# A change to a kernel

A Trainium2 kernel in raw Bass. Each change is traced through the code before it is run; then its result is given, and at the end why.

## The inputs

From the reference program:

~~~python
kernel_name = 'mk_seq_preln_d2_jaxref_r4_53f6dd'
~~~

The reference program's inputs, by name, type and shape:

~~~text
L0_attn_x: float32 [4, 1024, 256]
L0_attn_ln_w: float32 [256]
L0_attn_ln_b: float32 [256]
L0_attn_Wi: float32 [64, 256]
L0_attn_bi: float32 [64]
L0_attn_Wf: float32 [64, 256]
L0_attn_bf: float32 [64]
L0_attn_Wz: float32 [64, 256]
L0_attn_bz: float32 [64]
L0_attn_Wo: float32 [64, 256]
L0_attn_bo: float32 [64]
L0_attn_Wp: float32 [256, 64]
L0_attn_bp: float32 [256]
L0_ffn_w12: float32 [8, 1024, 256]
L0_ffn_w3: float32 [8, 256, 512]
L0_ffn_gate_w: float32 [8, 256]
L1_attn_Q: float32 [64, 256, 16]
L1_attn_K: float32 [64, 256, 16]
L1_attn_V: float32 [64, 256, 16]
L1_attn_W: float32 [256, 64, 16]
L1_ffn_gate_w: bfloat16 [32, 256]
L1_ffn_bias: float32 [32]
L1_ffn_W1: bfloat16 [32, 256, 128]
L1_ffn_W3: bfloat16 [32, 256, 128]
L1_ffn_W2: bfloat16 [32, 128, 256]
L1_ffn_sw1: bfloat16 [128, 256]
L1_ffn_sw3: bfloat16 [128, 256]
L1_ffn_sw2: bfloat16 [256, 128]
~~~

## The kernel

This version passes the check below. Parts that the changes do not touch are left out, as marked.

~~~python
from contextlib import ExitStack
import concourse.bass as bass
from concourse import mybir
F32 = mybir.dt.float32
F32R = mybir.dt.float32r
BF16 = mybir.dt.bfloat16
I32 = mybir.dt.int32
U32 = mybir.dt.uint32
ALU = mybir.AluOpType
ACT = mybir.ActivationFunctionType
AX_X = mybir.AxisListType.X
P = 128
EPS = 1e-5
BIG = -1e30
class Steps:
    def __init__(self, eng, sem):
        self.eng, self.sem, self.base, self.n, self.i, self.per = eng, sem, 0, 0, None, 0
# ... lines 18 to 25 left out
    def done(self, ins):
        ins.then_inc(self.sem, 1)
        self.n += 1
    def sync(self):
        at = self.base + self.n
        self.eng.wait_ge(self.sem, at if self.i is None else self.i * self.per + at)
def network(nc, x_in, a_params, w12T, w3T, gate0T, wqkT, wvT, woT, swT, bias1, W1, W3, W2, out):
    B, S, D = x_in.shape
    T = B * S
# ... lines 35 to 39 left out
    NH, DQ = wqkT.shape[2], wqkT.shape[3] // 2
    N = (a_params.shape[1] - 3 * D - 4 - 2 * KD) // (4 * KD)
# ... lines 42 to 45 left out
    GT = G * P
# ... lines 47 to 52 left out
    NPAIR = NH // 2
    QT = S // P
    NC2 = S // 512
# ... lines 56 to 59 left out
    TOK, GATE = D, D + 1
    FIRST, GAP, SECOND = D + 1, D + 2, D + 3
    routed0 = nc.dram_tensor("routed0", (E0 * REGION, D + 4), F32).ap()
# ... lines 63 to 68 stand in the diff
            return ctx.enter_context(nc.sbuf_tensor(name, shape, dt))
        def sem(name):
            return ctx.enter_context(nc.semaphore(name))
        X = sb("X", [P, NT, D])
        ident = sb("ident", [P, P])
        ones = sb("ones", [P, P])
        tri = sb("tri", [P, P], BF16)
        onesb = sb("onesb", [P, P], BF16)
        identb = sb("identb", [P, P], BF16)
# ... lines 78 to 93 left out
        def place(name, shape, dt=F32):
            n = 2 if dt == BF16 else 4
            for s in shape[1:]:
                n *= s
            t = nc.alloc_sbuf_tensor_at(name, shape, dt, offset=at[0])
            at[0] += (n + 31) // 32 * 32
            assert at[0] <= arena_at + 4 * arena_size, (name, at[0] - arena_at - 4 * arena_size)
            return t
        PS = ctx.enter_context(nc.psum_tensor("PS", [P, 8, 512], F32))
# ... lines 103 to 173 left out
        BLOCKS = [(c, j) for c in range(NC2) for j in range(4 * (c + 1))]
        CHUNKS = [(t, c) for t in range(QT) for c in range(t // 4 + 1)]
        ROUND = 3
        ROUNDS = len(BLOCKS) // ROUND
        WIDTH = [512 - max(0, j * P - c * 512) for c, j in BLOCKS]
        P_SPLIT = max(sum(WIDTH[r * ROUND:(r + 1) * ROUND]) for r in range(0, ROUNDS, 2))
        P_SIZE = P_SPLIT + max(sum(WIDTH[r * ROUND:(r + 1) * ROUND]) for r in range(1, ROUNDS, 2))
        P_AT = [P_SPLIT * (m // ROUND % 2) + sum(WIDTH[m // ROUND * ROUND:m]) for m in range(len(BLOCKS))]
        ST_BANK = (4, 5, 1)
# ... lines 183 to 193 stand in the diff
        c_k1 = [place(f"c_k1_{h}", [P, S], F32R) for h in range(2)]
        c_q2 = [place(f"c_q2_{h}", [P, S], F32R) for h in range(2)]
        c_k2 = [place(f"c_k2_{h}", [P, S], F32R) for h in range(2)]
# ... lines 197 to 199 left out
        c_v = place("c_v", [P, QT, NH * DQ])
        c_vh = [place(f"c_vh_{h}", [P, QT, DQ]) for h in range(2)]
# ... lines 202 to 208 stand in the diff
        at[0] = after_tiles
        c_wqkf = place("c_wqkf", [P, KD, NH, P])
# ... lines 211 to 260 left out
        s_pass = sem("wait_passed")
# ... lines 262 to 304 left out
        s_cwo = sem("c_output_weights_loaded")
# ... lines 306 to 309 left out
        s_ctp = sem("c_xn_transposed")
        s_cxh = sem("c_xT_hi_ready")
# ... lines 312 to 320 left out
        s_cmT = sem("c_max_transposed")
        s_cm = sem("c_max_rows_ready")
        s_cT = sem("c_scoresT_ready")
        s_cP = sem("c_probs_ready")
        s_cPu = sem("c_probs_multiplied")
# ... lines 326 to 332 stand in the diff
        s_dax = sem("d_sums_started")
        s_dgt = sem("d_expert_gates_taken")
# ... lines 335 to 392 left out
        def all_rstds(dve, st, t=0, n=NT):
# ... lines 394 to 397 left out
        def apply_norm(dve, t, rows, xn_ready):
            for q in range(G):
                dve.tensor_scalar(rows[:, q, :], tile_of(t, q), means[:, bass.ds(t + q, 1)], rstds[:, bass.ds(t + q, 1)],
                                  ALU.subtract, ALU.mult).then_inc(xn_ready, 1)
        def transpose_group(pe, bank, rows):
            for k in range(KD):
                for q in range(G):
                    ins = pe.transpose(PS[:, bank + k, q * P:(q + 1) * P], rows[:, q, k * P:(k + 1) * P], ident[:, :])
            return ins
# ... lines 407 to 414 stand in the diff
                table[name] = (r, at[r] + 1)
                at[r] += 1
            return table
# ... lines 418 to 444 stand in the diff
        @block.sync
        def _(sp):
# ... lines 447 to 455 left out
            for g in range(NG):
                sp.wait_ge(s_x1, (g + 1) * G)
                sp.dma_start(acc0[g * GT:(g + 1) * GT, :].rearrange("(q p) d -> p q d", p=P), X[:, g * G:(g + 1) * G, :]).then_inc(s_xs, 16)
            sp.dma_start(acc0[T:T + P, :], zeros[:, :]).then_inc(s_xs, 16)
# ... lines 460 to 462 left out
            with sp.Fori(0, E1) as r:
                sp.dma_start(routed1[bass.ds(r * C1, C1), :].rearrange("(a p) d -> p a d", p=P), b_empty[:, :, :]).then_inc(s_dz, 16)
            with sp.Fori(0, NT + C1 // P) as r:
                sp.dma_start(acc[1][bass.ds(r * P, P), :], zeros[:, :]).then_inc(s_dax, 16)
# ... lines 467 to 469 left out
            sp.sem_inc(s_pass, 1)
            for e in range(E0):
                row = sp.value_load(b_zrowi[0:1, e:e + 1], min_val=0, max_val=E0 * REGION - P)
                sp.dma_start(routed0[bass.ds(row, P), :], b_tail[:, :]).then_inc(s_bzero, 16)
# ... lines 474 to 477 left out
            with sp.Fori(0, TILES0 // 2) as i:
                for j in range(2):
# ... lines 480 to 482 left out
                    sp.dma_start(b_xt[:, j, :], routed0[bass.ds(row, P), :]).then_inc(s_bin[j], 16)
            sp.wait_ge(s_dz, 16 * E1)
            finish_stage(sp, 2)
            def stage_weights(head, h):
                for n in range(2):
# ... lines 488 to 498 stand in the diff
                    if last < NH:
                        sp.wait_ge(s_cPu, H * len(BLOCKS) + 2 * ROUND)
                        stage_v(hp * 2 + (h + 1), 1 - h)
# ... lines 502 to 531 stand in the diff
            for h in range(2):
                sp.wait_ge(s_cw[h], B * NPAIR * 32)
            sp.dma_start(d_swb[:, :], swT).then_inc(s_dl, 16)
            sp.dma_start(d_bias[:, 0, :], bias1.rearrange("(a e) -> a e", a=1).broadcast_to([P, E1])).then_inc(s_dl, 16)
            finish_stage(sp, 3)
            def load_weights(e, q):
                sp.wait_ge(s_dec, e + 1)
                sp.wait_ge(s_dec2, e + 1)
                for n, w in enumerate((W1, W3)):
                    sp.dma_start(d_wb[:, q, n * D:(n + 1) * D].rearrange("p (k i) -> p k i", k=KD),
                                 w[bass.ds(e, 1), :, :].rearrange("e (k p) i -> p (e k) i", p=P)).then_inc(s_dw[q], 16)
                sp.dma_start(d_wb[:, q, 2 * D:3 * D], W2[bass.ds(e, 1), :, :].rearrange("e i d -> i (e d)")).then_inc(s_dw[q], 16)
            def load_rows(e, q):
                sp.wait_ge(s_det, e + 1)
                sp.wait_ge(s_dgt, e * 2 + 2)
                sp.dma_start(d_xe[:, q, :, :], routed1[bass.ds(e * C1, C1), :].rearrange("(a p) d -> p a d", p=P)).then_inc(s_dxe[q], 16)
            for q in range(EBUF):
                load_weights(q, q)
            with sp.Fori(0, NG) as g:
                sp.wait_ge(s_dsa, g * (G // 2) + (G // 2 + 1))
                sp.dma_start(acc[0][bass.ds(g * GT, GT), :].rearrange("(q p) d -> p q d", p=P), X[:, bass.ds(g * G, G), :]).then_inc(s_dax, 16)
# ... lines 553 to 569 left out
        def _(pool):
# ... lines 571 to 611 left out
            pool.sem_inc(s_pass, 1)
            pool.dma_start(c_wqkf[:, :, :, :], wqkT).then_inc(s_cl, 16)
            pool.dma_start(c_wvf[:, :, :], wvT).then_inc(s_cl, 16)
            def add_rows(n, r):
# ... lines 616 to 619 left out
                pool.sem_inc(s_pass, 1)
# ... lines 621 to 624 left out
            with pool.Fori(0, TILES0 // BY - 1) as i:
                for r in range(BY):
                    add_rows(i * BY + (r + BY), r)
# ... lines 628 to 634 stand in the diff
                                       base=0, pattern=[[1, P]], channel_multiplier=-1))
            st.sync()
            pool.sem_inc(s_cset, 1)
            def copy_k(H, h):
                pool.wait_ge(s_cqs, H * 6 + 6)
                pool.sem_inc(s_pass, 1)
                pool.tensor_copy(c_k2[h][0:DQ, :], c_k1[h][0:DQ, :].bitcast(F32)).then_inc(s_ck2, 1)
            def head_adds(b, hp, h, nxt):
                H = b * NH + hp * 2 + h
                final = isinstance(hp, int) and hp == NPAIR - 1
                for m, (c, j) in enumerate(BLOCKS):
                    off = max(0, j * P - c * 512)
                    pool.wait_ge(s_cP, H * len(BLOCKS) + (m + 1 + ROUND))
                    done, p = H * len(BLOCKS) + (m + 2 * ROUND), c_p[:, P_AT[m]:P_AT[m] + WIDTH[m]]
                    if j == 0:
                        pool.wait_ge(s_cD, H * NC2 + (c + 1))
                        pool.sem_inc(s_pass, 1)
                        if c == 0:
                            pool.tensor_copy(c_den[c][:, :], p).then_inc(s_cPa, 1)
                    elif j == 1 and c > 0:
                        pool.sem_inc(s_pass, 1)
                        pool.tensor_tensor(c_den[c][:, :], c_p[:, P_AT[m - 1]:P_AT[m - 1] + WIDTH[m - 1]], p, ALU.add).then_inc(s_cPa, 2)
# ... lines 657 to 720 left out
        def _(act):
# ... lines 722 to 729 left out
            with act.Fori(0, B // 2) as p:
# ... lines 731 to 736 left out
                for g in range(4):
                    act.wait_ge(s_agate, p * 4 + (g + 1))
                    dst = (a_lf, a_li, a_z, a_o)[g]
                    fn = (ACT.Identity, ACT.Identity, ACT.Tanh, ACT.Tanh)[g]
                    src = PS[:, 2 * (g % 2):2 * (g % 2) + 2, :].rearrange("p a n -> p (a n)")
                    act.activation(dst[:, :], src, fn, bias=a_hbo[:, 0:1] if g == 3 else a_bias[:, g:g + 1],
                                   scale=0.5 if g == 3 else 1.0).then_inc(s_agev, 1)
# ... lines 744 to 775 left out
            def take_y(n, r):
                act.wait_ge(s_by, n + 1)
                act.wait_ge(s_btk, n + 3)
                if not (isinstance(n, int) and n < BY):
                    act.wait_ge(s_bst, n * 16 - 16 * (BY - 1))
                act.sem_inc(s_pass, 1)
                act.activation(b_y[:, r, :], PS[:, 6 + r % 2, 0:D], ACT.Identity, bias=zeros[:, 0:1],
                               scale=b_wt[:, r:r + 1]).then_inc(s_bye, 1)
# ... lines 784 to 803 left out
            with act.Fori(0, NPAIR) as hp:
                act.activation(c_wqk[0][:, :, bass.ds(hp * 2, 2), :], c_wqkf[:, :, bass.ds(hp * 2, 2), :], ACT.Copy).then_inc(s_cwh, 1)
                act.activation(c_wv[0][:, :, bass.ds(hp * P, P)], c_wvf[:, :, bass.ds(hp * P, P)], ACT.Copy).then_inc(s_cwh, 1)
            act.wait_ge(s_cwl, 2 * NPAIR)
# ... lines 808 to 812 left out
            def take_xT(batch, g):
                for k in range(KD):
                    act.wait_ge(s_ctp, batch * (KD * S // GT) + (g * KD + k + 1))
                    act.activation(c_xT[0][:, k, g * GT:(g + 1) * GT], PS[:, 2 + k, :], ACT.Copy).then_inc(s_cxh, 1)
            def take_v(batch, a, table):
                for t in range(QT):
                    act.wait_ge(s_cv, batch * (2 * QT) + (a * QT + t + 1))
                    act.activation(c_v[:, t, a * 512:(a + 1) * 512], PS[:, 2 + t % 2, :], ACT.Copy).then_inc(s_turn[t % 2], 1)
                for n in (QT - 2, QT - 1):
                    r, turn = table[f"V{a * QT + n}"]
                    act.wait_ge(s_turn[r], turn + 1)
                act.sem_inc(s_cve, 1)
            def take_max(H):
# ... lines 826 to 832 stand in the diff
                dst, src = ((c_q1[h][DQ:P, cols], PS[0:DQ, 0, :]), (c_q1[h][0:DQ, cols], PS[0:DQ, 0, :]),
                            (c_k1[h][0:DQ, cols], PS[DQ:P, 0, :]))[part]
                act.activation(dst, src, ACT.Copy).then_inc(s_cqs, 1)
            def probabilities(H, m):
                skip = P if WIDTH[m] == P else 0
                act.wait_ge(s_cT, H * len(BLOCKS) + (m + 1))
                act.wait_ge(s_cPu, H * len(BLOCKS) + (m // ROUND * ROUND + ROUND))
# ... lines 840 to 881 stand in the diff
            for g in range(S // GT):
                take_xT(0, g)
            for a in range(2):
                take_v(0, a, first_turns())
# ... lines 886 to 897 left out
            def router_tanhs(g, j):
                act.wait_ge(s_dtp, g + 1)
                act.activation(d_xT[j][:, :, :].rearrange("p k t -> p (k t)"),
                               PS[:, 6:8, :].rearrange("p a n -> p (a n)"), ACT.Copy).then_inc(s_dxT, 1)
                act.wait_ge(s_dsc, g + 1)
                act.activation(d_th[j][:, :, :].rearrange("p g e -> p (g e)"), PS[:, j, 0:G * E1], ACT.Tanh, scale=0.5).then_inc(s_dth, 1)
# ... lines 904 to 923 left out
            def take_y(e, half, q, reused=True):
                act.wait_ge(s_dey, e + (EBUF + 1))
                act.wait_ge(s_dgt, e * 2 + (2 * EBUF + 2))
                if reused:
                    act.wait_ge(s_dyst[q % 2], half * 32 - 32)
                act.sem_inc(s_pass, 1)
                for a in range(C1 // P):
                    act.activation(d_y[:, q % YBUF, a, :], PS[:, 4 + q % 2, a * D:(a + 1) * D], ACT.Identity,
                                   bias=zeros[:, 0:1], scale=d_gate[:, q, a:a + 1]).then_inc(s_dye, 1)
# ... lines 933 to 963 left out
        def _(dve):
# ... lines 965 to 1193 left out
            def make_xn(batch, g):
                if g:
                    dve.wait_ge(s_ctp, batch * (KD * S // GT) + g * KD)
                for q in range(G):
                    t = batch * QT + (g * G + q)
                    dve.tensor_scalar(xn[:, q, :], tile_of(t, 0), means[:, bass.ds(t, 1)], rstds[:, bass.ds(t, 1)],
                                      ALU.subtract, ALU.mult).then_inc(s_cxn, 1)
            def low_xT(batch, g):
                for k in range(KD):
                    dve.wait_ge(s_cxh, batch * (KD * S // GT) + (g * KD + k + 1))
                    dve.tensor_tensor(c_xT[1][:, k, g * GT:(g + 1) * GT], PS[:, 2 + k, :],
                                      c_xT[0][:, k, g * GT:(g + 1) * GT].bitcast(F32), ALU.subtract).then_inc(s_turn[k], 1)
            def split_lo(H, h, c, k):
                cols = slice(c * 512, (c + 1) * 512)
                dst, rows, hi = ((c_q2[h][0:DQ, cols], slice(0, DQ), c_q1[h]), (c_k1[h][DQ:P, cols], slice(DQ, P), c_k1[h]))[k]
                dve.wait_ge(s_cqs, H * 6 + (c * 3 + k + 2))
                dve.tensor_tensor(dst, PS[rows, 0, :], hi[0:DQ, cols].bitcast(F32), ALU.subtract).then_inc(s_cks, 1)
# ... lines 1211 to 1239 stand in the diff
                pair = b * NPAIR + hp
                H = pair * 2 + h
                final = isinstance(hp, int) and hp == NPAIR - 1
# ... lines 1243 to 1281 stand in the diff
                        head_steps(b, hp, h, nxt, first, par)
                pair_steps(0, True, 0)
                with dve.Fori(0, NPAIR // 2 - 1) as i:
                    for n in range(2):
                        pair_steps(i * 2 + (n + 1), False, 1 - n)
# ... lines 1287 to 1294 stand in the diff
                dve.sem_inc(s_pass, 1)
                if nxt:
                    batch_moments(b)
            for g in range(S // GT):
# ... lines 1299 to 1311 left out
            table = first_turns()
# ... lines 1313 to 1466 left out
        def _(pe):
# ... lines 1468 to 1507 left out
            def count_before(g):
                pe.wait_ge(s_boh, g + 1)
                for q in range(G):
                    dst = PS[:, 1, q * E0:(q + 1) * E0]
# ... lines 1512 to 1578 left out
            last = TILES0 - 1
# ... lines 1580 to 1585 left out
            second_layer(last, 1, expert_of(last))
            finish_stage(pe, 2)
            pe.sem_inc(s_cPu, 2 * ROUND)
            pe.sem_inc(s_cPa, 2 * ROUND)
# ... lines 1590 to 1595 stand in the diff
            def transpose_x(batch, g, table):
                pe.wait_ge(s_cxn, batch * QT + (g + 1) * G)
                for k in range(KD):
                    r, turn = table[f"X{g * KD + k}"]
                    pe.wait_ge(s_turn[r], turn)
# ... lines 1601 to 1603 left out
            def values(batch, a, table):
                for t in range(QT):
                    r, turn = table[f"V{a * QT + t}"]
                    pe.wait_ge(s_turn[r], turn)
# ... lines 1608 to 1624 left out
            def scores(H, h, n, use):
                t, c = CHUNKS[n]
                w = min(512, (t + 1) * P - c * 512)
                if n in (0, 4):
                    pe.wait_ge(s_cks, H * 4 + (4 if n else 2))
# ... lines 1630 to 1639 stand in the diff
                skip = P if WIDTH[m] == P else 0
                q = slice(c * 512 + off - skip, (c + 1) * 512)
                n = WIDTH[m] + skip
                bank = ST_BANK[m % ROUND]
                diagonal = j * P >= c * 512
                if m == 0:
                    pe.wait_ge(s_cm, H * 16 + 16)
                    pe.wait_ge(s_ck2, H + 1)
# ... lines 1648 to 1656 stand in the diff
                if m == 0:
                    pe.wait_ge(s_cvh[h], nth * 16 + 16)
                pe.wait_ge(s_cP, H * len(BLOCKS) + (m + 1 + ROUND))
                for a in range(2):
# ... lines 1661 to 1663 left out
                    first, n = (tiles[0] - t0), len(tiles)
                    if n == 2:
                        at = P_AT[m] + first * P
                        moving = c_p[:, at:at + 3 * P].rearrange("p (n q) -> p n q", n=3)[:, 0:3:2, :]
                        dst = PS[a * DQ:(a + 1) * DQ, 6 + c, 0:256].rearrange("p (n q) -> p n q", n=2)
                    else:
                        moving = c_p[:, P_AT[m] + first * P:P_AT[m] + (first + 1) * P]
                        dst = PS[a * DQ:(a + 1) * DQ, 6 + c, P:2 * P]
                    ins = pe.matmul(dst, c_vh[h][:, j, :], moving, start=(j == 0), stop=(t0 == 2 + a))
# ... lines 1673 to 1696 stand in the diff
                        scores(H + 1, 1 - h, n, table[f"M{n}"])
                def maxima_ahead(*chunks):
                    for n in chunks * more:
                        scores(H + 2, h, n, table[f"N{n}"])
# ... lines 1701 to 1716 stand in the diff
                    transpose_x(b + 1, 0, table)
                    maxima(7, 8)
                else:
# ... lines 1720 to 1733 stand in the diff
                    projections(0, 1, 2)
# ... lines 1735 to 1742 stand in the diff
                        pe.wait_ge(s_turn[r], turn + 1)
                projections(3, 4)
                maxima_ahead(0)
                projections(5)
# ... lines 1747 to 1765 stand in the diff
                        head_products(b, hp, h, nxt, first, par)
                pair_products(0, True, 0)
                with pe.Fori(0, NPAIR // 2 - 1) as i:
                    for n in range(2):
                        pair_products(i * 2 + (n + 1), False, 1 - n)
# ... lines 1771 to 1787 stand in the diff
            for step in range(3):
                project(0, 0, 0, step)
            pe.wait_ge(s_cset, 3)
            for n in range(4):
                scores(0, 0, n, table[f"M{n}"])
            for step in range(3, 6):
                project(0, 0, 0, step)
            for step in range(3):
# ... lines 1796 to 1808 stand in the diff
            pe.wait_ge(s_cks, B * NH * 4)
            pe.wait_ge(s_dcast, 1)
# ... lines 1811 to 1830 left out
            def count_before(g):
                pe.wait_ge(s_doh, g + 1)
                for q in range(G):
                    dst = PS[:, 2, q * E1:(q + 1) * E1]
# ... lines 1835 to 1951 left out
~~~

## The check

Each version is built for the chip and then run in the instruction-level simulator with its race detector on. The run must end, and the outputs must be finite and agree with the reference within bounds. A version can fail by a data race, a semaphore race, a deadlock, NaN or inf, wrong values, a read of memory that it has not written, or a refusal by the build. The simulator fills memory that was never written with NaN and refuses most reads of bytes that still belong to an earlier tile.

## Change 1, to the kernel above

~~~diff
--- before.py
+++ after.py
@@ -63,6 +63,7 @@
     acc0 = nc.dram_tensor("acc0", (T + P, D), F32).ap()
     W_ROW = D + 1 + E1
     routed1 = nc.dram_tensor("routed1", (E1 * C1, W_ROW), F32).ap()
+    rden = nc.dram_tensor("rden", (2, S), F32).ap()
     acc = [nc.dram_tensor(f"acc1_{j}", (T + 2 * P, D), F32).ap() for j in range(2)]
     with ExitStack() as ctx:
         def sb(name, shape, dt=F32):
@@ -183,11 +184,12 @@
         at[0] = arena_at
         c_wqk = [place(f"c_wqk{n}", [P, KD, NH, P], F32R) for n in ("_hi", "_lo")]
         c_wv = [place(f"c_wv{n}", [P, KD, NH * DQ], F32R) for n in ("_hi", "_lo")]
-        c_wo = place("c_wo", [P, NPAIR, D])
+        c_wo = [place(f"c_wo_{n}", [P, D]) for n in range(2)]
         c_xT = [place(f"c_xT{n}", [P, KD, S], F32R) for n in ("_hi", "_lo")]
         c_st = [[place(f"c_st{n}_{h}", [P, KD, P], F32R) for n in ("_hi", "_lo")] for h in range(2)]
         c_maskq = place("c_maskq", [P, 512], BF16)
         c_maskk = place("c_maskk", [P, P], BF16)
+        c_pick = place("c_pick", [P, NC2, 32])
         c_mr = place("c_mr", [QT, P], F32R)
         heads_at = at[0]
         c_q1 = [place(f"c_q1_{h}", [P, S], F32R) for h in range(2)]
@@ -202,7 +204,8 @@
         c_p = place("c_p", [P, P_SIZE])
         c_den = [place(f"c_den_{c}", [P, 512]) for c in range(NC2)]
         c_max = place("c_max", [P, QT])
-        c_rden = place("c_rden", [P, 256])
+        c_rden = [place(f"c_rden_{h}", [P, P]) for h in range(2)]
+        c_rrow = place("c_rrow", [P, S])
         c_yT = [place(f"c_yT_{n}", [P, S]) for n in range(2)]
         at[0] = router_at
         c_wvf = place("c_wvf", [P, KD, NH * DQ])
@@ -326,7 +329,10 @@
         s_cPa = sem("c_probs_added")
         s_cD = sem("c_den_ready")
         s_cr = sem("c_den_inverted")
-        s_cyn = sem("c_y_normalised")
+        s_cyn = sem("c_y_taken")
+        s_crs = sem("c_inverses_stored")
+        s_crl = sem("c_inverses_spread")
+        s_cym = sem("c_y_normalised")
         s_cz = sem("c_z_ready")
         s_turn = [sem(f"c_turn_over{r}") for r in range(2)]
         s_dz = sem("d_rows_emptied")
@@ -407,8 +413,8 @@
         def finish_stage(eng, n):
             eng.drain().then_inc(stage_end, 1)
             eng.wait_ge(stage_end, 5 * n)
-        def turns(r, heads, ahead, pairs, vs, xts):
-            return heads * (len(CHUNKS) // 2 + (1 if r == 0 else 0)) + 2 * ahead + pairs * (QT // 4) + vs * QT + xts * (S // GT)
+        def turns(r, heads, ahead, zs, vs, xts):
+            return heads * (len(CHUNKS) // 2 + (1 if r == 1 else 0)) + 2 * ahead + zs + vs * QT + xts * (S // GT)
         def turn_table(order, before):
             at, table = list(before), {}
             for name, r in order:
@@ -418,27 +424,29 @@
         def head_turns(b, hp, h, nxt, first):
             final = isinstance(hp, int) and hp == NPAIR - 1
             fetch = nxt and final
-            follows, more, zs = nxt or not (final and h == 1), nxt or not final, h == 0 and not first
-            pair = b * NPAIR + hp
+            follows, more, zs = nxt or not (final and h == 1), nxt or not final, not first
             order = [(f"M{n}", n % 2) for n in (4, 5, 6)] * follows
             order += [(f"X{k}", k) for k in range(KD)] * (fetch and h == 0)
-            order += [(f"M{n}", n % 2) for n in (7, 8, 9, 10, 11)] * follows
+            order += [("M7", 1)] * follows
+            order += [(f"Z{n}", n % 2) for n in (2, 3)] * (zs and h == 1)
+            order += [(f"M{n}", n % 2) for n in (8, 9, 10, 11)] * follows
             order += [(f"X{KD + k}", k) for k in range(KD)] * (fetch and h == 0)
-            order += [("T", 0)] * follows
+            order += [("T", 1)] * follows
             order += [(f"N{n}", n % 2) for n in range(4)] * more
-            order += [(f"Z{n}", n % 2) for n in range(QT // 2)] * zs
-            return turn_table(order, [turns(r, heads=pair * 2 + (h + 1), ahead=1 if follows else 0, pairs=pair - 1 if zs else pair,
+            order += [(f"Z{n}", n % 2) for n in (0, 1)] * (zs and h == 0)
+            return turn_table(order, [turns(r, heads=(b * NPAIR + hp) * 2 + (h + 1), ahead=1 if follows else 0,
+                                            zs=b * (2 * NPAIR) if first else (b * NPAIR + hp) * 2 + (h - 2),
                                             vs=b + 1, xts=b + (2 if fetch and h else 1)) for r in range(2)])
         def batch_turns(b, nxt):
             order = [(f"V{n}", n % 2) for n in range(QT)] * nxt
             order += [(f"Z{n}", n % 2) for n in range(QT // 2)]
             order += [(f"V{QT + n}", n % 2) for n in range(QT)] * nxt
-            return turn_table(order, [turns(r, heads=b * NH + (NH + 1 if nxt else NH), ahead=1 if nxt else 0, pairs=b * NPAIR + (NPAIR - 1),
+            return turn_table(order, [turns(r, heads=b * NH + (NH + 1 if nxt else NH), ahead=1 if nxt else 0, zs=b * (2 * NPAIR) + (2 * NPAIR - 2),
                                             vs=b + 1, xts=b + (2 if nxt else 1)) for r in range(2)])
         def first_turns():
             order = [(f"X{g * KD + k}", k) for g in range(S // GT) for k in range(KD)]
             order += [(f"V{n}", n % 2) for n in range(2 * QT)]
-            order += [(f"M{n}", n % 2) for n in range(len(CHUNKS))] + [("T", 0)] + [(f"N{n}", n % 2) for n in range(4)]
+            order += [(f"M{n}", n % 2) for n in range(len(CHUNKS))] + [("T", 1)] + [(f"N{n}", n % 2) for n in range(4)]
             return turn_table(order, [0, 0])
         GP = 2 * S // GT
         BW_LOADS = E0 * KD + KH + 1
@@ -488,11 +496,20 @@
                     sp.dma_start(c_st[h][n][:, :, :].bitcast(F32), c_wqk[n][:, :, bass.ds(head, 1), :].rearrange("p k a c -> p k (a c)").bitcast(F32)).then_inc(s_cw[h], 16)
             def stage_v(head, h):
                 sp.dma_start(c_vh[h][:, :, :], c_v[:, :, bass.ds(head * DQ, DQ)]).then_inc(s_cvh[h], 16)
-            def stage_max(h, use):
+            def stage_max(H, h, use):
                 sp.wait_ge(s_turn[use[0]], use[1] + 1)
                 sp.dma_start(c_q2[h][DQ:DQ + 1, :].rearrange("a (t q) -> a t q", t=QT).bitcast(F32),
                              c_mr[:, :].bitcast(F32)).then_inc(s_cm, 16)
-            def head_operands(b, hp, h, nxt, first):
+            def stage_wo(hp, n):
+                sp.dma_start(c_wo[n][:, :], woT[:, bass.ds(hp, 1), :].rearrange("p a d -> p (a d)")).then_inc(s_cwo, 16)
+            def spread_inverses(H, h):
+                sp.wait_ge(s_cr, H + 1)
+                for c in range(NC2):
+                    sp.dma_start(rden[h:h + 1, c * 512:(c + 1) * 512].rearrange("a (g q) -> (a g) q", g=4),
+                                 c_rden[h][c:P:32, :]).then_inc(s_crs, 16)
+                sp.wait_ge(s_crs, H * 32 + 32)
+                sp.dma_start(c_rrow[h * DQ:(h + 1) * DQ, :], rden[h:h + 1, :].broadcast_to([DQ, S])).then_inc(s_crl, 16)
+            def head_operands(b, hp, h, nxt, first, par):
                 H = b * NH + hp * 2 + h
                 last = hp * 2 + h + 1 if isinstance(hp, int) else 0
                 if nxt or last < NH:
@@ -502,30 +519,38 @@
                     if nxt or last + 2 < NH:
                         sp.wait_ge(s_cqk, H * NC2 + 2 * NC2)
                         stage_weights(hp * 2 + (h + 3) if last + 2 < NH else last + 2 - NH, 1 - h)
-                    stage_max(1 - h, head_turns(b, hp, h, nxt, first)["T"])
+                if h == 1 or not first:
+                    spread_inverses(H - 1, 1 - h)
+                if nxt or last < NH:
+                    stage_max(H + 1, 1 - h, head_turns(b, hp, h, nxt, first)["T"])
+                if h == 1 and (nxt or last < NH):
+                    sp.wait_ge(s_cz, (b * NPAIR + hp) * (QT // 2) + QT)
+                    stage_wo(hp + 1 if last < NH else 0, 1 - par)
             def batch_operands(b, nxt):
-                def pair_operands(hp, first):
+                def pair_operands(hp, first, par):
                     for h in range(2):
-                        head_operands(b, hp, h, nxt, first)
+                        head_operands(b, hp, h, nxt, first, par)
                 sp.wait_ge(s_cve, b * 2 + 1)
                 stage_v(0, 0)
                 sp.wait_ge(s_cve, b * 2 + 2)
                 sp.sem_inc(s_pass, 1)
-                pair_operands(0, True)
-                with sp.Fori(0, NPAIR - 3) as i:
-                    pair_operands(i + 1, False)
-                for hp in (NPAIR - 2, NPAIR - 1):
-                    pair_operands(hp, False)
+                pair_operands(0, True, 0)
+                with sp.Fori(0, NPAIR // 2 - 2) as i:
+                    for n in range(2):
+                        pair_operands(i * 2 + (n + 1), False, 1 - n)
+                for hp in (NPAIR - 3, NPAIR - 2, NPAIR - 1):
+                    pair_operands(hp, False, hp % 2)
+                spread_inverses(b * NH + (NH - 1), 1)
             sp.wait_ge(s_bst, 16 * TILES0)
             for g in range(NG):
                 sp.dma_start(X[:, g * G:(g + 1) * G, :], acc0[g * GT:(g + 1) * GT, :].rearrange("(q p) d -> p q d", p=P)).then_inc(s_x[g], 16)
-            sp.dma_start(c_wo[:, :, :], woT).then_inc(s_cwo, 16)
+            stage_wo(0, 0)
             sp.wait_ge(s_cwl, 2 * NPAIR)
             for h in range(2):
                 stage_weights(h, h)
             sp.wait_ge(s_cqk, NC2)
             stage_weights(2, 0)
-            stage_max(0, first_turns()["T"])
+            stage_max(0, 0, first_turns()["T"])
             with sp.Fori(0, B - 1) as b:
                 batch_operands(b, True)
             batch_operands(B - 1, False)
@@ -628,7 +653,10 @@
             finish_stage(pool, 2)
             st.done(pool.memset(c_maskq[:, :], 0.0))
             st.done(pool.memset(c_maskk[:, :], 0.0))
-            st.sync()
+            st.done(pool.memset(c_pick[:, :, :], 0.0))
+            st.sync()
+            for c in range(NC2):
+                st.done(pool.memset(c_pick[:, c, :].rearrange("p (n s) -> p n s", s=NC2)[:, :, c], 1.0))
             st.done(pool.affine_select(out=c_maskq[:, 512 - P:512], in_=c_maskq[:, 512 - P:512], compare_op=ALU.is_ge, fill=1.0,
                                        base=0, pattern=[[-1, P]], channel_multiplier=1))
             st.done(pool.affine_select(out=c_maskk[:, :], in_=c_maskk[:, :], compare_op=ALU.is_ge, fill=1.0,
@@ -826,7 +854,15 @@
                 act.wait_ge(s_cmT, H + 1)
                 if not (isinstance(H, int) and H == 0):
                     act.wait_ge(s_cm, H * 16)
-                act.activation(c_mr[:, :], PS[0:QT, 2, 0:P], ACT.Copy, scale=-1.0).then_inc(s_turn[0], 1)
+                act.activation(c_mr[:, :], PS[0:QT, 3, 0:P], ACT.Copy, scale=-1.0).then_inc(s_turn[1], 1)
+            def take_y(H, pair, h, c, yT):
+                act.wait_ge(s_cPu, H * len(BLOCKS) + (2 * ROUND + (4, len(BLOCKS))[c]))
+                if h == 0 and c == 0:
+                    act.wait_ge(s_cz, pair * (QT // 2) + QT // 2)
+                for a in range(2):
+                    dst = yT[h * DQ:(h + 1) * DQ, c * 512:(c + 1) * 512].rearrange("p (n a q) -> p n a q", n=2, a=2)[:, :, a, :]
+                    act.activation(dst, PS[a * DQ:(a + 1) * DQ, 6 + c, 0:256].rearrange("p (n q) -> p n q", n=2),
+                                   ACT.Copy).then_inc(s_cyn, 1)
             def split_hi(H, h, c, part):
                 cols = slice(c * 512, (c + 1) * 512)
                 act.wait_ge(s_cqk, H * NC2 + (c + 1))
@@ -840,42 +876,52 @@
                 act.wait_ge(s_cPa, H * len(BLOCKS) + (m // ROUND * ROUND + ROUND))
                 act.activation(c_p[:, P_AT[m]:P_AT[m] + WIDTH[m]], PS[:, ST_BANK[m % ROUND], skip:skip + WIDTH[m]], ACT.Exp,
                                scale=ATT_SCALE).then_inc(s_cP, 1)
-            def head_exps(b, hp, h, nxt):
-                H = b * NH + hp * 2 + h
+            def head_exps(b, hp, h, nxt, first, par):
+                pair = b * NPAIR + hp
+                H = pair * 2 + h
                 final = isinstance(hp, int) and hp == NPAIR - 1
                 fetch = nxt and final and h == 0
                 follows, more = nxt or not (final and h == 1), nxt or not final
-                for m in (3, 4, 5):
+                def splits_hi(c, *parts):
+                    for part in parts * more:
+                        split_hi(H + 2, h, c, part)
+                probabilities(H, 3)
+                if h == 1 or not first:
+                    take_y(H - 1, pair + (h - 1), 1 - h, 1, c_yT[par if h else 1 - par])
+                for m in (4, 5):
                     probabilities(H, m)
                 if fetch:
                     take_xT(b + 1, 0)
-                for m in (6, 7, 8):
+                else:
+                    splits_hi(0, 0, 1)
+                for m in (6, 7):
                     probabilities(H, m)
+                if not fetch:
+                    splits_hi(0, 2)
+                probabilities(H, 8)
                 if fetch:
                     take_xT(b + 1, 1)
-                if more:
-                    for part in range(3):
-                        split_hi(H + 2, h, 0, part)
+                    splits_hi(0, 0, 1, 2)
+                take_y(H, pair, h, 0, c_yT[par])
                 probabilities(H, 9)
                 if follows:
                     take_max(H + 1)
                 for m in (10, 11):
                     probabilities(H, m)
-                if more:
-                    for part in range(3):
-                        split_hi(H + 2, h, 1, part)
+                splits_hi(1, 0, 1, 2)
                 if follows:
                     for m in (0, 1, 2):
                         probabilities(H + 1, m)
             def batch_exps(b, nxt):
-                def pair_exps(hp):
+                def pair_exps(hp, first, par):
                     for h in range(2):
-                        head_exps(b, hp, h, nxt)
-                pair_exps(0)
+                        head_exps(b, hp, h, nxt, first, par)
+                pair_exps(0, True, 0)
                 with act.Fori(0, NPAIR // 2 - 1) as i:
                     for n in range(2):
-                        pair_exps(i * 2 + (n + 1))
-                pair_exps(NPAIR - 1)
+                        pair_exps(i * 2 + (n + 1), False, 1 - n)
+                pair_exps(NPAIR - 1, False, 1)
+                take_y(b * NH + (NH - 1), b * NPAIR + (NPAIR - 1), 1, 1, c_yT[1])
                 if nxt:
                     for a in range(2):
                         take_v(b + 1, a, batch_turns(b, nxt))
@@ -1211,29 +1257,27 @@
             def maximum(H, n, table, name):
                 t, c = CHUNKS[n]
                 w = min(512, (t + 1) * P - c * 512)
-                dst = c_max[:, t:t + 1]
+                dst, src = c_max[:, t:t + 1], PS[:, 2 + n % 2, 0:w]
                 dve.wait_ge(s_cS, H * len(CHUNKS) + (n + 1))
                 if (t + 1) * P > (c + 1) * 512:
-                    dve.tensor_reduce(dst, PS[:, 2 + n % 2, 0:w], AX_X, ALU.max).then_inc(s_turn[n % 2], 1)
+                    dve.tensor_reduce(dst, src, AX_X, ALU.max).then_inc(s_turn[n % 2], 1)
                     return
                 if c:
                     r, turn = table[f"{name}{n - 1}"]
                     dve.wait_ge(s_turn[r], turn + 1)
                 dve.sem_inc(s_pass, 1)
-                dve.tensor_tensor_reduce(PS[:, 2 + n % 2, 0:w], PS[:, 2 + n % 2, 0:w], c_maskq[:, 512 - w:512], 1.0,
-                                         dst if c else BIG, ALU.add, ALU.max, dst).then_inc(s_turn[n % 2], 1)
-            def normalise_y(H, h, c, yT):
-                dve.wait_ge(s_cD, H * NC2 + (c + 1 + NC2))
-                dve.wait_ge(s_cyn, H * (2 * NC2) + (2 * c + 2 * NC2))
-                dve.reciprocal(c_rden[:, :], PS[:, 6 + c, 256:512]).then_inc(s_cr, 1)
-                dve.wait_ge(s_cr, H * NC2 + (c + 1))
-                for a in range(2):
-                    dst = yT[h * DQ:(h + 1) * DQ, c * 512:(c + 1) * 512].rearrange("p (n a q) -> p n a q", n=2, a=2)[:, :, a, :]
-                    dve.tensor_tensor(dst, PS[a * DQ:(a + 1) * DQ, 6 + c, 0:256].rearrange("p (n q) -> p n q", n=2),
-                                      c_rden[a * DQ:(a + 1) * DQ, :].rearrange("p (n q) -> p n q", n=2), ALU.mult).then_inc(s_cyn, 1)
-            def add_z(b, pair):
-                for n in range(QT // 2):
-                    dve.wait_ge(s_cz, pair * (QT // 2) + (n + 1))
+                dve.tensor_tensor_reduce(src, src, c_maskq[:, 512 - w:512], 1.0, dst if c else BIG, ALU.add, ALU.max, dst).then_inc(s_turn[n % 2], 1)
+            def invert(H, h):
+                dve.wait_ge(s_cD, H * NC2 + 2 * NC2)
+                dve.reciprocal(c_rden[h][:, :], PS[:, 6, 256:384]).then_inc(s_cr, 1)
+            def normalise_y(pair, yT):
+                dve.wait_ge(s_cyn, pair * (4 * NC2) + 6 * NC2)
+                dve.wait_ge(s_crl, pair * 32 + 32)
+                dve.sem_inc(s_pass, 1)
+                dve.tensor_tensor(yT[:, :], yT[:, :], c_rrow[:, :], ALU.mult).then_inc(s_cym, 1)
+            def add_z(b, pair, units):
+                for n in units:
+                    dve.wait_ge(s_cz, pair * (QT // 2) + (n + 1 + QT))
                     x = X[:, bass.ds(b * QT + 2 * n, 2), :].rearrange("p a d -> p (a d)")
                     dve.scalar_tensor_tensor(x, PS[:, 2 + n % 2, :], Z_SCALE, x, ALU.mult, ALU.add).then_inc(s_turn[n % 2], 1)
             def head_steps(b, hp, h, nxt, first, par):
@@ -1243,39 +1287,48 @@
                 fetch = nxt and final and h == 0
                 follows, more = nxt or not (final and h == 1), nxt or not final
                 table = head_turns(b, hp, h, nxt, first)
+                def maxima(*chunks):
+                    for n in chunks * follows:
+                        maximum(H + 1, n, table, "M")
+                def maxima_ahead(*chunks):
+                    for n in chunks * more:
+                        maximum(H + 2, n, table, "N")
                 if fetch:
                     for r in range(2):
                         dve.wait_ge(s_cvh[r], b * (16 * NPAIR) + 16 * NPAIR)
                     dve.sem_inc(s_pass, 1)
                     make_xn(b + 1, 0)
-                if follows:
-                    for n in (4, 5, 6):
-                        maximum(H + 1, n, table, "M")
+                maxima(4, 5)
+                if h == 1 or not first:
+                    invert(H - 1, 1 - h)
+                maxima(6)
                 if fetch:
                     low_xT(b + 1, 0)
-                if follows:
-                    for n in (7, 8):
-                        maximum(H + 1, n, table, "M")
+                maxima(7)
+                if h == 1 and not first:
+                    add_z(b, pair - 1, (2, 3))
+                maxima(8)
                 if fetch:
                     make_xn(b + 1, 1)
-                if h == 1 or not first:
-                    normalise_y(H - 1, 1 - h, 1, c_yT[par if h else 1 - par])
-                if follows:
-                    for n in (9, 10, 11):
-                        maximum(H + 1, n, table, "M")
-                if fetch:
+                    maxima(9, 10, 11)
                     low_xT(b + 1, 1)
-                if more:
                     for k in range(2):
                         split_lo(H + 2, h, 0, k)
-                    for n in range(4):
-                        maximum(H + 2, n, table, "N")
-                normalise_y(H, h, 0, c_yT[par])
-                if more:
-                    for k in range(2):
-                        split_lo(H + 2, h, 1, k)
+                else:
+                    maxima(9)
+                    for k in range(2 * more):
+                        split_lo(H + 2, h, 0, k)
+                        maxima(10 + k)
+                    if not more:
+                        maxima(10, 11)
+                maxima_ahead(0, 1)
                 if h == 0 and not first:
-                    add_z(b, pair - 1)
+                    normalise_y(pair - 1, c_yT[1 - par])
+                maxima_ahead(2, 3)
+                for k in range(2 * more):
+                    split_lo(H + 2, h, 1, k)
+                if h == 0 and not first:
+                    add_z(b, pair - 1, (0, 1))
             def batch_steps(b, nxt):
                 def pair_steps(hp, first, par):
                     for h in range(2):
@@ -1287,8 +1340,9 @@
                 pair_steps(NPAIR - 1, False, 1)
                 if not nxt:
                     all_rstds(dve, st, 0, NT - QT)
-                normalise_y(b * NH + (NH - 1), 1, 1, c_yT[1])
-                add_z(b, b * NPAIR + (NPAIR - 1))
+                invert(b * NH + (NH - 1), 1)
+                normalise_y(b * NPAIR + (NPAIR - 1), c_yT[1])
+                add_z(b, b * NPAIR + (NPAIR - 1), range(QT // 2))
                 for n in (QT // 2 - 2, QT // 2 - 1):
                     r, turn = batch_turns(b, nxt)[f"Z{n}"]
                     dve.wait_ge(s_turn[r], turn + 1)
@@ -1590,6 +1644,7 @@
             pe.sem_inc(s_cP, ROUND)
             pe.sem_inc(s_cyn, 2 * NC2)
             pe.sem_inc(s_cD, NC2)
+            pe.sem_inc(s_cz, QT)
             for r in range(2):
                 pe.sem_inc(s_turn[r], 1)
             parts = ((0, 0), (1, 0), (0, 1))
@@ -1630,10 +1685,10 @@
                 pe.wait_ge(s_turn[use[0]], use[1])
                 pe.matmul(PS[:, 2 + n % 2, 0:max(w, 256)], c_q1[h][:, t * P:(t + 1) * P], c_k1[h][:, c * 512:c * 512 + max(w, 256)],
                           start=True, stop=True).then_inc(s_cS, 1)
-            def transpose_max(H, use, last):
-                for r, turn in (use, (last[0], last[1] + 1)):
+            def transpose_max(H, table):
+                for r, turn in ((table["M10"][0], table["M10"][1] + 1), table["T"]):
                     pe.wait_ge(s_turn[r], turn)
-                pe.transpose(PS[0:QT, 2, 0:P], c_max[:, :], ident[:, :]).then_inc(s_cmT, 1)
+                pe.transpose(PS[0:QT, 3, 0:P], c_max[:, :], ident[:, :]).then_inc(s_cmT, 1)
             def scores_t(H, h, m):
                 c, j = BLOCKS[m]
                 off = 512 - WIDTH[m]
@@ -1648,9 +1703,12 @@
                 pe.wait_ge(s_cP, H * len(BLOCKS) + (m + 1))
                 pe.matmul(PS[:, bank, 0:n], c_k1[h][:, j * P:(j + 1) * P], c_q1[h][:, q], start=True, stop=False)
                 ins = pe.matmul(PS[:, bank, 0:n], c_k2[h][:, j * P:(j + 1) * P], c_q2[h][:, q], start=False, stop=not diagonal)
-                if diagonal:
-                    ins = pe.matmul(PS[:, bank, skip:skip + P], identb[:, :], c_maskk[:, :], start=False, stop=True)
-                ins.then_inc(s_cT, 1)
+                if not diagonal:
+                    ins.then_inc(s_cT, 1)
+            def mask_t(*blocks):
+                for m in blocks:
+                    skip = P if WIDTH[m] == P else 0
+                    pe.matmul(PS[:, ST_BANK[m % ROUND], skip:skip + P], identb[:, :], c_maskk[:, :], start=False, stop=True).then_inc(s_cT, 1)
             def outputs(H, nth, h, m):
                 c, j = BLOCKS[m]
                 t0 = max(0, j - 4 * c)
@@ -1673,24 +1731,26 @@
                 ins.then_inc(s_cPu, 1)
             def denominators(H, c):
                 pe.wait_ge(s_cPa, H * len(BLOCKS) + (2 * ROUND + (4, len(BLOCKS))[c]))
-                d = c_den[c][:, :].rearrange("p (n a q) -> p n a q", n=2, a=2)
-                for a in range(2):
-                    ins = pe.matmul(PS[a * DQ:(a + 1) * DQ, 6 + c, 256:512].rearrange("p (n q) -> p n q", n=2),
-                                    ones[:, 0:DQ], d[:, :, a, :], start=True, stop=True)
+                if c == 0:
+                    pe.wait_ge(s_cyn, H * (2 * NC2) + 3 * NC2)
+                for g in range(4):
+                    ins = pe.matmul(PS[g * 32:(g + 1) * 32, 6, 256:384], c_pick[:, c, :], c_den[c][:, g * P:(g + 1) * P],
+                                    start=(c == 0), stop=(c == NC2 - 1))
                 ins.then_inc(s_cD, 1)
-            def z_of(pair, hp, yT, n, use):
+            def z_of(pair, q, n, use):
                 pe.wait_ge(s_turn[use[0]], use[1])
+                pe.wait_ge(s_cwo, pair * 16 + 16)
                 for a in range(2):
                     t = 2 * n + a
-                    ins = pe.matmul(PS[:, 2 + n % 2, a * D:(a + 1) * D], yT[:, t * P:(t + 1) * P],
-                                    c_wo[:, bass.ds(hp, 1), :].rearrange("p a d -> p (a d)"), start=True, stop=True)
+                    ins = pe.matmul(PS[:, 2 + n % 2, a * D:(a + 1) * D], c_yT[q][:, t * P:(t + 1) * P],
+                                    c_wo[q][:, :], start=True, stop=True)
                 ins.then_inc(s_cz, 1)
             def head_products(b, hp, h, nxt, first, par):
                 pair = b * NPAIR + hp
                 H = pair * 2 + h
                 final = isinstance(hp, int) and hp == NPAIR - 1
                 fetch = nxt and final and h == 0
-                follows, more, zs = nxt or not (final and h == 1), nxt or not final, h == 0 and not first
+                follows, more, zs = nxt or not (final and h == 1), nxt or not final, not first
                 table = head_turns(b, hp, h, nxt, first)
                 def maxima(*chunks):
                     for n in chunks * follows:
@@ -1701,16 +1761,24 @@
                 def projections(*steps):
                     for n in steps * more:
                         project(H + 2, pair + 1, h, n)
+                def z_units(*units):
+                    for n in units * zs:
+                        z_of(pair - 1, 1 - par, n, table[f"Z{n}"])
                 def outputs_of(r):
                     for m in range(r * ROUND, (r + 1) * ROUND):
                         c, j = BLOCKS[m]
                         if j == 0:
                             pe.wait_ge(s_cyn, H * (2 * NC2) + (2 * c + 2))
+                            if c == 0 and (h == 1 or not first):
+                                pe.wait_ge(s_cr, H)
                         outputs(H, pair, h, m)
                 scores_t(H, h, 3)
+                mask_t(3)
                 maxima(4)
                 scores_t(H, h, 4)
                 maxima(5)
+                if h == 1 or not first:
+                    denominators(H - 1, 1)
                 scores_t(H, h, 5)
                 maxima(6)
                 if fetch:
@@ -1720,14 +1788,17 @@
                     projections(0)
                     maxima(7)
                     projections(1)
+                    if h == 1:
+                        z_units(2, 3)
+                    projections(2)
                     maxima(8)
-                    projections(2)
                 outputs_of(0)
                 scores_t(H, h, 6)
                 maxima(9)
                 scores_t(H, h, 7)
                 maxima(10)
                 scores_t(H, h, 8)
+                mask_t(8)
                 maxima(11)
                 if fetch:
                     transpose_x(b + 1, 1, table)
@@ -1735,8 +1806,9 @@
                 outputs_of(1)
                 for m in (9, 10, 11):
                     scores_t(H, h, m)
+                mask_t(9, 10, 11)
                 if follows:
-                    transpose_max(H + 1, table["T"], table["M11"])
+                    transpose_max(H + 1, table)
                 if fetch:
                     for k in range(KD):
                         r, turn = table[f"X{KD + k}"]
@@ -1747,19 +1819,18 @@
                 maxima_ahead(1)
                 denominators(H, 0)
                 outputs_of(2)
-                maxima_ahead(2, 3)
+                maxima_ahead(2)
                 if follows:
-                    for m in (0, 1, 2):
+                    scores_t(H + 1, 1 - h, 0)
+                maxima_ahead(3)
+                if follows:
+                    for m in (1, 2):
                         scores_t(H + 1, 1 - h, m)
-                if zs:
-                    pe.wait_ge(s_cyn, pair * (4 * NC2) + 2 * NC2)
-                    for n in (0, 1):
-                        z_of(pair - 1, hp - 1, c_yT[1 - par], n, table[f"Z{n}"])
+                    mask_t(0, 1, 2)
                 outputs_of(3)
-                denominators(H, 1)
-                if zs:
-                    for n in (2, 3):
-                        z_of(pair - 1, hp - 1, c_yT[1 - par], n, table[f"Z{n}"])
+                if h == 0 and zs:
+                    pe.wait_ge(s_cym, pair)
+                    z_units(0, 1)
             def batch_products(b, nxt):
                 def pair_products(hp, first, par):
                     for h in range(2):
@@ -1771,17 +1842,17 @@
                 pair_products(NPAIR - 1, False, 1)
                 pair = b * NPAIR + (NPAIR - 1)
                 table = batch_turns(b, nxt)
+                denominators(b * NH + (NH - 1), 1)
                 if nxt:
                     values(b + 1, 0, table)
-                pe.wait_ge(s_cyn, pair * (4 * NC2) + 6 * NC2)
+                pe.wait_ge(s_cym, pair + 1)
                 for n in range(QT // 2):
-                    z_of(pair, NPAIR - 1, c_yT[1], n, table[f"Z{n}"])
+                    z_of(pair, 1, n, table[f"Z{n}"])
                 if nxt:
                     values(b + 1, 1, table)
             table = first_turns()
             for g in range(S // GT):
                 transpose_x(0, g, table)
-            pe.wait_ge(s_cwo, 16)
             pe.wait_ge(s_cwl, 2 * NPAIR)
             for a in range(2):
                 values(0, a, table)
@@ -1796,13 +1867,14 @@
                 project(1, 0, 1, step)
             for n in range(4, len(CHUNKS)):
                 scores(0, 0, n, table[f"M{n}"])
-            transpose_max(0, table["T"], table["M11"])
+            transpose_max(0, table)
             for step in range(3, 6):
                 project(1, 0, 1, step)
             for n in range(4):
                 scores(1, 1, n, table[f"N{n}"])
             for m in range(ROUND):
                 scores_t(0, 0, m)
+            mask_t(0, 1, 2)
             with pe.Fori(0, B - 1) as b:
                 batch_products(b, True)
             batch_products(B - 1, False)
~~~

### Trace

1. Hunks in diff order.
   - DRAM `rden` (2, S) is new.
   - `c_wo` becomes two [P, D] slots. `c_pick`, `c_rrow` and two `c_rden` tiles are new or reshaped.
   - Semaphores `s_crs`, `s_crl` and `s_cym` are new, and `s_cyn` now means "taken".
   - Turn tables: T moves to r=1, and Z units are split across both heads.
   - SP: `stage_max` takes H. `stage_wo` (`s_cwo`) and `spread_inverses` (`s_cr`, `s_crs`, `s_crl`) are added.
   - Pool: memsets of `c_pick`.
   - ACT: `take_max` reads bank 3, `take_y` reads banks 6 and 7, and the splits are reordered.
   - DVE: `invert` reads bank 6, `normalise_y` works in place, `add_z` takes units.
   - PE: `s_cz` is seeded with QT, masks are split into `mask_t`, `denominators` uses bank 6, and `z_of` waits on `s_cwo`. The single `pe.wait_ge(s_cwo, 16)` is removed.

2. Space. With D=256 and NPAIR=8, the old `c_wo` took 8192 bytes per partition and the new pair takes 2048. `c_rrow` adds 4096 and `c_pick` 256, while `c_rden` stays at 1024. The end of the arena moves down, so this closes.

3. Turn counts. `first_turns` gives X 2, V 8, M 6 and N 2 on each r, plus T on r=1. `turns(heads=1, ahead=1, zs=0, vs=1, xts=1)` gives 6+2+0+8+2 = 18, plus 1 on r=1, which matches. For a middle pair p, h=0 uses zs = 2p-2 (pairs up to p-2, two per r). h=1 uses 2p-1, after units 0 and 1. For the last pair, `batch_turns` uses 14 per batch, then four units. The PE order M7, Z2, Z3, M8 equals the DVE order. T needs M10 on r=0, and M11 is the turn before T on r=1. All of this agrees.

4. Does the bank-6 accumulation in `denominators` survive the gap between c=0 and c=1? c=0 runs with `start=True` after `outputs_of(1)`, so blocks 0..3 of bank 6 are finished. It waits `s_cyn >= 4H+6`; with a seed of 4, that means `take_y(H, c=0)` is done. c=1 runs in head H+1 before `outputs_of(0)`, the next `start=True` in that bank. The Trainium skill's PSUM page says a first matmul clears bits over the whole bank and the written quadrants, and none intervenes here. `c_pick` puts c in rows r%2==c, so `c_rden[h][c:P:32, :]` picks rows g*32+c, and every reciprocal row is a real sum. This closes.

5. Is bank 6 read by DVE while PE writes it? `invert(H-1)` waits `s_cD >= 2(H-1)+4`, which is the seed 2 plus all of H-1. The next write, `outputs` m=0, waits `s_cr >= H`. ACT reads bank 7 only after `s_cPu`, and block 4 of the next head waits `s_cyn >= 4H+4`. No collision is found.

6. Can `c_rden`, `rden` or `c_rrow` be overwritten early? For pair p, `normalise_y` waits `s_crl >= 32p+32`, so both spreads of p have landed. `invert(2p+2)` follows on the same strict-FIFO VectorE queue, and SP stores only after its `s_cr`. `s_crs` is waited to its full running total before anything else is issued on it. `s_crl` is waited at the total of a pair, and the next pair's loads come after that wait. These close.

7. `c_yT` reuse. `take_y` at h=0, c=0 waits `s_cz >= 4p+4` = 8 + 4(p-1), so all units of pair p-2 are done. Normalisation waits `s_cyn >= 8p+12`, the full pair. `z_of` follows `s_cym`. This closes.

8. Deadlock. In head H, PE issues `denominators(H-1,1)` before `scores_t(5)`. DVE `invert` then frees `outputs_of(0)`. SP `spread_inverses` needs only that inversion, then does `stage_max`. DVE `normalise_y` comes after N0 and N1, and PE needs only those for N2 and N3. `take_y(H, c=0)` precedes `probabilities(9)` and needs block 3, which PE issues earlier. No cycle appears.

9. Masks. m=0..3 and 8..11 are diagonal. `s_cT` rises for 3 by `mask_t(3)`, then by 4, 5, 6, 7, then `mask_t(8)`, then 9..11. Order is kept, and no other start hits those banks in between.

10. `s_cwo` carries loads for two slots on one semaphore. The issue is `stage_wo(hp + 1 ..., 1 - par)` with `then_inc(s_cwo, 16)`. The consumer is `pe.wait_ge(s_cwo, pair * 16 + 16)`. Can load pair+1 start before load pair is known to be complete?
   - Pair 0, h=1: SP waits `s_cz >= 0*4+8`, which the seed already meets. It then issues load 1 into `c_wo[1]`. Load 0 has had no waiter, because the start-up `pe.wait_ge(s_cwo, 16)` was removed. z(0) in pair 1 waits `s_cwo >= 16`.
   - Pair 3, h=1: SP waits `s_cz >= 20` = 8+12, so z(0..2) are done. z(2) waited only `s_cwo >= 48`, i.e. loads 0..2. Load 3 (issued in pair 2) has no waiter when load 4 is issued. z(3) then waits `>= 64`, which sixteen increments drawn from loads 3 and 4 together can meet.
   - Last pair of a batch: load of the next batch's slot 0 is issued the same way.

11. Do other SP waits order them? `s_cqk`, `s_cPu`, `s_cr`, `s_crs` and `s_turn` all concern other data, and no printed line waits on `s_cwo` except `z_of`. The Trainium skill's DMA page says completion is not FIFO per issuing engine, and that two DMAs in flight on one semaphore can satisfy a wait before the first has landed. It asks for one semaphore per in-flight slot. `s_cw[h]`, `s_cvh[h]` and `s_dw[q]` follow that; `s_cwo` does not.

12. Weighing. Dataflow, turn counts and banks hold up, so values should be right on the usual timing. The one unguarded place is `s_cwo`: wait 16 in z(0) can be met by increments of load 0 and load 1, and `c_wo[0]` could be read before it is full. That missing order exists on every schedule, starting with the first pair, whether or not the bytes are late. The forecast is a semaphore race on `s_cwo`, with some doubt over whether the detector treats loads issued far apart on one queue as ordered.

Verdict before the run: it fails with a semaphore race (chance of passing: 35 in 100).

### Result

The version passed the check. It also gave the right result on a Trainium2 chip.

## Why change 1 passed

A near version failed with a data race:

~~~text
PsumBankConflict: PSUM bank conflict (core 0): PE WRITE(PS) and the earlier Activation READ(PS) both use PSUM bank 3, partitions 0-31, and nothing orders them: the earlier instruction is Activation instruction #725 and engine PE is only synchronized with Activation instructions through #723.
Prior Instruction I-5221 : ACT Activation wait:S[c_xn_transposed]>=R[Activation_tmp_5218] out=[dt.float32r@c_xT_hi_119_set+1536:[[2048, 128], [1, 512]]] in=[dt.float32@PS_set+1536:[[4096, 128], [1, 512]], 0, 1, 0] func=ActivationFunctionType.Copy  update:S[c_xT_hi_ready]++1
[cut]
~~~

From that version to this one:

~~~diff
--- before.py
+++ after.py
@@ -1687,6 +1687,6 @@
                           start=True, stop=True).then_inc(s_cS, 1)
             def transpose_max(H, table):
-                for use in (table["M10"], table["M11"]):
-                    pe.wait_ge(s_turn[use[0]], use[1] + 1)
+                for r, turn in ((table["M10"][0], table["M10"][1] + 1), table["T"]):
+                    pe.wait_ge(s_turn[r], turn)
                 pe.transpose(PS[0:QT, 3, 0:P], c_max[:, :], ident[:, :]).then_inc(s_cmT, 1)
             def scores_t(H, h, m):
~~~

The easiest place to break is bank 3. `take_max` now reads it and `transpose_max` writes it, where bank 2 served before. `transpose_max` waits `((table["M10"][0], table["M10"][1] + 1), table["T"])`.

In an ordinary head, T directly follows M11 on r=1, so T's turn equals M11's turn plus one. In the fetch head, `order` puts the `X{KD + k}` entries between M11 and T. T's turn then also counts `low_xT(b + 1, 1)`. That subtraction waits on `s_cxh`, so ACT's copy out of bank 3 is finished as well.

The near version waited only for M10 and M11, each plus one. Its message names that ACT copy: input at `PS_set+1536` (bank 3), output at `c_xT_hi` offset 1536, which is k=1, g=1. PE's write there was unordered.

The rule comes from the message and the PSUM skill page: two engines on the same bank and quadrant need an order.

The `c_wo` loads hold too. After load p, SP issues a 128-partition `stage_v`. PE waits for its full `s_cvh` count before T, and SP's `stage_max` waits for T before it issues load p+1. The DMA page's strongly ordered increment therefore puts load p in place first. Which ordering rule the checker used is not shown.

The trace in hindsight. Steps 10, 11 and 12 went wrong. Step 11 says the other SP waits "all concern other data" and stops there. The DMA page says a semaphore increment lands only after every earlier write from that SDMA engine, across queues.

`stage_v(hp * 2 + (h + 1), 1 - h)` in head h=0 follows load p on SP and covers 128 partitions, so all 16 engines. PE's `pe.wait_ge(s_cvh[h], nth * 16 + 16)` precedes `transpose_max`, and `stage_max` waits for T just before `stage_wo`. So loads p and p+1 are never in flight together, and step 10's "together can meet" is false. Step 12 repeats the error: its wait of 16 cannot be met by increments of load 1 while load 0 is still in flight, so the "missing order" it forecasts a race from does not exist. That printed chain was not followed.

Step 3 is also too general: "M11 is the turn before T on r=1" fails in the fetch head, where `X{KD + 1}` stands between. No step visited ACT's bank 3 read in `take_xT(b + 1, 1)`, the real risk. The trace's other counts stand.

To carry over. When a PSUM result moves to another bank, list every engine's use of that bank in the special iterations as well, and check that the wait counts the last of them. Before calling a shared DMA semaphore racy, follow the full-count waits on later DMAs of the same queue that span all 16 engines.
